# Attention-pooled history recommender with a Dice-activated dense head

A Trainium2 kernel in raw Bass, and a series of changes to it. Each change is traced through the code, then its result is given.

The kernel walks tiles of 128 users, each cut into 32 slots and 16 steps of two slots, with one instruction program per engine and semaphores as the only order between them. The vector engine builds one-hot digit rows in `onehot_hi` (four slots, `n % 4`), and the scalar engine fills rows `HI:HB` of the same slots from `lo_terms` in `lo_rows`. The tensor engine transposes these rows, reads scores through them, and later multiplies them with `scaled_lo` to sum attention weights; the scalar engine copies the PSUM results out, except the scores in `sel`, which the vector engine's `pick` reduces. Small jobs that share the PSUM buffer `misc` run in chosen slots, numbered by `misc_before` and paced by `misc_full` and `misc_copied`. Pool makes digits, splits scores and gathers embedding rows, the sync engine moves tables and sums by DMA, and a dense head runs after the last tile.

## The inputs

The reference program's inputs, by name, type and shape:

~~~text
r_user: int32 [2048, 1]
r_item: int32 [2048, 3]
r_rec_his: int32 [2048, 200, 3]
L0_rec_table_user: float32 [6250, 64]
L0_rec_table_i1: float32 [1000, 32]
L0_rec_table_i2: float32 [1000, 32]
L0_rec_table_i3: float32 [1000, 32]
L0_rec_w_att1: float32 [36, 384]
L0_rec_b_att1: float32 [36]
L0_rec_w_att2: float32 [1, 36]
L0_rec_b_att2: float32 [1]
L0_rec_w1: float32 [200, 256]
L0_rec_b1: float32 [200]
L0_rec_a1: float32 [200]
L0_rec_g1: float32 [200]
L0_rec_be1: float32 [200]
L0_rec_w2: float32 [80, 200]
L0_rec_b2: float32 [80]
L0_rec_a2: float32 [80]
L0_rec_g2: float32 [80]
L0_rec_be2: float32 [80]
L0_rec_w3: float32 [1, 80]
L0_rec_b3: float32 [1]
~~~

## The kernel

This version passes the check below. Parts that the changes do not touch are left out, as marked.

~~~python
from contextlib import ExitStack
import concourse.bass as bass
from concourse import mybir
F32 = mybir.dt.float32
BF16 = mybir.dt.bfloat16
I32 = mybir.dt.int32
U32 = mybir.dt.uint32
ALU = mybir.AluOpType
ACT = mybir.ActivationFunctionType
AX = mybir.AxisListType
FEAT = (1, 2, 0)
def build(nc, r_user, r_item, r_his, table_user, table_i1, table_i2, table_i3, w_att1, b_att1,
          w_att2, b_att2, w1, b1, a1, g1, be1, w2, b2, a2, g2, be2, w3, b3, out):
    B, HIST, NF = r_his.shape
    V, D = table_i1.shape
    VU, DU = table_user.shape
    HID = w_att1.shape[0]
    H1, H2 = w1.shape[0], w2.shape[0]
    tables = (table_i1, table_i2, table_i3)
    E = NF * D
    EPS = 1e-8
    ROUND = 1.5 * 2.0 ** 23
    POS = HIST // 2
    HI, LO = 40, 25
    MID = LO // 2
    FAR = 2.0 ** 100
    HB = HI + 2
    HJ, U = NF * HB, NF * LO
    TILE, HALF = 128, 64
    TILES = B // TILE
    STEPS = 16
    SLOTS = 32
    QUADS = HALF // 2
    MH = H1 // 2
    ROUNDS = ((0, 7), (7, 13), (13, 19), (19, 25))
    assert HI * LO == V and HJ <= 126 and STEPS * 8 == TILE and 2 * POS == HIST
    with ExitStack() as ctx:
        def sb(name, shape, dt=F32):
            return ctx.enter_context(nc.sbuf_tensor(name, shape, dt))
        def pb(name, shape, dt=F32):
            return ctx.enter_context(nc.psum_tensor(name, shape, dt))
        def sem(name):
            return ctx.enter_context(nc.semaphore(name))
# ... lines 44 to 157 left out
        weightsum_in = sem("weightsum_in")
        misc_full = sem("misc_full")
        misc_copied = sem("misc_copied")
        dve_tail = sem("dve_tail")
        dve_tail_pre = sem("dve_tail_pre")
# ... lines 163 to 168 left out
        pe_passed = sem("pe_passed")
        sp_passed = sem("sp_passed")
        item_kept = sem("item_kept")
        out_done = sem("out_done")
        def hi_rows(s4):
            return onehot_hi[:, s4, 0:4 * HJ * 4].rearrange("p (g v c) -> p g v c", v=HB, c=4)
        prologue = (["attw"] + [("tableT", i) for i in range(7)] + ["w1T", "w1uT", "w2T"]
                    + [("digit", 0, 0), ("digit", 1, 0), "item", "query"] + [("scoretab", r, 0) for r in range(4)])
        DIGITS0 = prologue.index(("digit", 1, 0)) + 1
        ITEM0 = prologue.index("item") + 1
        FIN = ["userT", "finish", "layer1"]
        in_slot = {0: ("scoretab", 0, 1), 1: ("scoretab", 1, 1), 2: ("scoretab", 2, 1), 3: ("scoretab", 3, 1),
                   7: ("digit", 0, 1), 8: ("digit", 1, 1), 10: "userT", 11: "finish", 12: "layer1",
                   16: "item", 17: "query", 18: ("scoretab", 0, 0), 19: ("scoretab", 1, 0), 20: ("scoretab", 2, 0), 21: ("scoretab", 3, 0),
                   23: ("digit", 0, 0), 24: ("digit", 1, 0)}
        order = sorted(in_slot)
        PER_TILE = len(order)
        def misc_before(t, slot):
            return t * PER_TILE + (len(prologue) + order.index(slot))
        N_SMALL = 2 * NF + 1 + 3 + 8
        FIRST = 13
        SC_LAG = 5
        ctx.enter_context(nc.allow_non_contiguous_dma(reason="a few hundred weights and ids, loaded once"))
        block = ctx.enter_context(nc.Block())
        @block.sync
        def _(sp):
            def await_ge(signal, value):
                sp.wait_ge(signal, value)
                if not isinstance(value, int):
                    sp.sem_inc(sp_passed, 1)
            his_rows = r_his.rearrange("b l f -> b (l f)")
            sp.dma_start(raw[:, :], his_rows[0:HALF, :]).then_inc(raw_in, 16)
            sp.dma_start(item_ids[:, :, :], r_item.rearrange("(t p) f -> p t f", p=TILE)).then_inc(item_ids_in, 16)
            wsrc = w_att1.rearrange("h (a f e) -> h a f e", a=4, f=NF)
# ... lines 203 to 218 left out
            def load_rows(h):
                await_ge(digits_b_ready, 2 * h)
                sp.dma_start(raw[:, :], his_rows[bass.ds(h * HALF, HALF), :]).then_inc(raw_in, 16)
            def place_scores(t, hb):
                g = 2 * t + hb
                await_ge(scores_split, 4 * g + 4)
                if isinstance(g, int) and g < 2:
                    sp.wait_ge(scoretab_zero, hb + 1)
                else:
                    await_ge(sel_full, 16 * g - 16)
                for j in range(NF):
                    r = slice(j * HB, j * HB + HI)
                    sp.dma_start(scoretab[r, hb, :, :, j * LO:(j + 1) * LO, :].rearrange("p q k l b -> p (q k) (l b)"),
                                 scores_b[r, :, :, :, :].rearrange("p q k l b -> p (q k) (l b)")
                                 ).then_inc(scoretab_in, 16)
            def collect_sums(t, w):
                k = 4 * t + w
                await_ge(wsum_copied, 8 * k + 8)
                if not (isinstance(k, int) and k < 1):
                    await_ge(weightsum_in, NF * 16 * k)
                if w == 0 and not (isinstance(t, int) and t == 0):
                    await_ge(misc_full, misc_before(t, 11) + 1)
                for j in range(NF):
                    r = slice(j * HB, (j + 1) * HB)
                    sp.dma_start(weightsum[r, w, :, :].rearrange("p l b -> p (l b)"),
                                 wsum_ring[r, w % 2, j * LO:(j + 1) * LO, :].rearrange("p l b -> p (l b)")
                                 ).then_inc(weightsum_in, 16)
            def tile(t, last=False):
                load_rows(2 * t + 1)
                if not (isinstance(t, int) and t == 0):
                    collect_sums(t - 1, 3)
                place_scores(t, 1)
                collect_sums(t, 0)
                if not last:
                    load_rows(2 * t + 2)
                collect_sums(t, 1)
                if not last:
                    place_scores(t + 1, 0)
                collect_sums(t, 2)
            place_scores(0, 0)
            tile(0)
            with sp.Fori(1, TILES - 1) as t:
                tile(t)
            tile(TILES - 1, last=True)
            collect_sums(TILES - 1, 3)
            sp.wait_ge(head_copied, 8)
            sp.dma_start(out.rearrange("(o b) -> o b", o=1), probs).then_inc(out_done, 16)
            sp.wait_ge(out_done, 16)
        @block.gpsimd
        def _(pool):
            n_step = [0]
            def await_ge(signal, value):
                pool.wait_ge(signal, value)
                if not isinstance(value, int):
                    pool.sem_inc(pool_passed, 1)
            def chain(ins):
                n_step[0] += 1
                ins.then_inc(pool_step, 1)
                pool.wait_ge(pool_step, n_step[0])
            def make_digits(h):
                await_ge(raw_in, (h + 1) * 16)
                pool.tensor_scalar(raw_f[:, :], raw[:, :], -float(MID), None, ALU.add).then_inc(raw_f_ready, 1)
                await_ge(raw_f_ready, h + 1)
                pool.tensor_scalar(digit_f, raw_f[:, :], 1.0 / LO, ROUND, ALU.mult, ALU.add).then_inc(digit_step, 1)
                await_ge(digit_step, 2 * h + 1)
                pool.tensor_scalar(digits_b[:, 1, :], digit_f, -ROUND, None, ALU.add).then_inc(digits_b_ready, 1)
                await_ge(digits_b_ready, 2 * h + 1)
                pool.tensor_scalar(digit_f, digit_f, -ROUND, float(LO), ALU.add, ALU.mult).then_inc(digit_step, 1)
                await_ge(digit_step, 2 * h + 2)
                pool.tensor_tensor(digits_b[:, 0, :], raw_f[:, :], digit_f, ALU.subtract).then_inc(digits_b_ready, 1)
            def make_keep(n, hb):
                d = [digits[:, hb, k, :, NF - 1, :] for k in range(2)]
                lo = digits[:, hb, 0, :, :, :].rearrange("p q j c -> p (q j) c")
                pool.tensor_tensor(lo_terms[:, hb, :, :, 1, :].rearrange("p q j c -> p (q j) c"), lo, lo, ALU.mult
                                   ).then_inc(lo_terms_ready, 1)
                pool.tensor_tensor(keep[:, hb, :, :], d[0], d[1], ALU.add).then_inc(keep_ready, 1)
                await_ge(keep_ready, 2 * n + 1)
                pool.tensor_scalar(keep[:, hb, :, :], keep[:, hb, :, :], -float(MID), None, ALU.is_gt
                                   ).then_inc(keep_ready, 1)
            def gather_items(t):
                pool.tensor_copy(ids_now[:, 0:NF], ids_u[:, bass.ds(t, 1), 0:NF].rearrange("p o f -> p (o f)")
                                 ).then_inc(ids_ready, 1)
                await_ge(ids_ready, 1 if isinstance(t, int) else 2 * t)
                for j in range(NF):
                    pool.indirect_dma_start(out=item_rows[:, j, :], out_offset=None, in_=tables[FEAT[j]],
                                            in_offset=bass.IndirectOffsetOnAxis(ap=ids_now[:, j:j + 1], axis=0)
                                            ).then_inc(item_rows_in, 16)
            def gather_users(t):
                pool.tensor_copy(ids_now[:, NF:NF + 1], ids_u[:, bass.ds(t, 1), NF:NF + 1].rearrange("p o f -> p (o f)")
                                 ).then_inc(ids_ready, 1)
                await_ge(ids_ready, 2 * TILES if isinstance(t, int) else 2 * t + 3)
                pool.indirect_dma_start(out=user_rows[:, :], out_offset=None, in_=table_user,
                                        in_offset=bass.IndirectOffsetOnAxis(ap=ids_now[:, NF:NF + 1], axis=0)
                                        ).then_inc(user_rows_in, 16)
# ... lines 313 to 336 left out
            def split_scores(copied, g, r):
                k = 4 * g + r
                lo = slice(*ROUNDS[r])
                full, part = scores_f[:, :, lo, :], [scores_b[:, :, i, lo, :] for i in range(3)]
                await_ge(misc_copied, copied)
                pool.tensor_tensor(part[1], full, part[0], ALU.subtract).then_inc(scores_step, 1)
                await_ge(scores_step, 2 * k + 1)
                pool.tensor_tensor(full, full, part[0], ALU.subtract).then_inc(scores_step, 1)
                await_ge(scores_step, 2 * k + 2)
                pool.tensor_tensor(part[2], full, part[1], ALU.subtract).then_inc(scores_split, 1)
            def step(t, n, last=False):
                split(t, n)
                if n in (1, 2, 3, 4):
                    split_scores(misc_before(t, n - 1) + 1, 2 * t + 1, n - 1)
                if n in (10, 11, 12, 13) and not last:
                    split_scores(misc_before(t, n + 8) + 1, 2 * t + 2, n - 10)
                if n == 0:
                    await_ge(misc_full, digit_read(t, 0))
                    make_digits(2 * t + 1)
                if n == 3 and not last:
                    await_ge(misc_full, item_read(t))
                    gather_items(t + 1)
                if n == 5:
                    await_ge(misc_copied, misc_before(t, 8) + 1)
                    make_keep(2 * t + 1, 1)
                if n == 7:
                    if not (isinstance(t, int) and t == 0):
                        await_ge(misc_full, misc_before(t, 10) + 1)
                    gather_users(t)
                if n == 8 and not last:
                    await_ge(misc_full, misc_before(t, 8) + 1)
                    make_digits(2 * t + 2)
                if n == 13 and not last:
                    await_ge(misc_copied, misc_before(t, 24) + 1)
                    make_keep(2 * t + 2, 0)
            def digit_read(t, _):
                return DIGITS0 if isinstance(t, int) and t == 0 else misc_before(t - 1, 24) + 1
            def item_read(t):
                return ITEM0 if isinstance(t, int) and t == 0 else misc_before(t - 1, 16) + 1
            chain(pool.memset(identf[:, :], 0.0))
            chain(pool.affine_select(out=identf[:, :], in_=identf[:, :], compare_op=ALU.not_equal, fill=1.0,
                                     base=0, pattern=[[-1, 128]], channel_multiplier=1))
            pool.tensor_copy(identb[:, :], identf[:, :]).then_inc(const_ready, 1)
            chain(pool.iota(iota_i[:, :, :], pattern=[[1, HI], [0, 4]], base=0, channel_multiplier=0))
            chain(pool.tensor_copy(iota_hi[:, :, :], iota_i[:, :, :]))
            chain(pool.iota(iota_i[:, 0:LO, :], pattern=[[1, LO], [0, 4]], base=-MID, channel_multiplier=0))
            chain(pool.tensor_copy(iota_lo[:, :, :], iota_i[:, 0:LO, :]))
            column = iota_lo[0:HI, :, 0]
            chain(pool.tensor_tensor(far_rows[:, 0, :], column, column, ALU.mult))
            pool.tensor_scalar(far_rows[:, 0, :], far_rows[:, 0, :], -FAR, None, ALU.mult).then_inc(far_made, 1)
            pool.tensor_scalar(far_rows[:, 1, :], column, 2.0 * FAR, None, ALU.mult).then_inc(far_made, 1)
            pool.sem_inc(const_ready, 1)
            await_ge(item_ids_in, 16)
            for c in range(NF + 1):
                rows = V if c < NF else VU
                src = item_ids[:, :, FEAT[c]] if c < NF else user_ids[:, :]
                if c == NF:
                    await_ge(user_ids_in, 16)
# ... lines 395 to 399 left out
            gather_items(0)
            await_ge(misc_copied, DIGITS0)
            make_keep(0, 0)
            for r in range(4):
                split_scores(len(prologue) - 3 + r, 0, r)
            for n in range(2):
                step(0, n)
# ... lines 407 to 412 left out
        def _(pe):
            def await_ge(signal, value):
                pe.wait_ge(signal, value)
                if not isinstance(value, int):
                    pe.sem_inc(pe_passed, 1)
            def hi_columns(s4, q, c):
                return onehot_hi[:, s4, q * HJ * 4 + c:q * HJ * 4 + c + 127 * 4 + 1:4]
            def transpose_hi(t, s):
                k = t * SLOTS + s
                pe.wait_ge(hi_ready, t * STEPS + s // 2 + 1)
                pe.wait_ge(lo_rows_ready, t * STEPS + s // 2 + 1)
                if not (isinstance(k, int) and k < 2):
                    pe.wait_ge(hiT_copied, k - 1)
                for c in range(8):
                    q = (s % 2) * 2 + c // 4
                    mm = pe.transpose(hiT_ps[:, s % 2, c * POS:(c + 1) * POS], hi_columns((s // 2) % 4, q, c % 4),
                                      identb[0:POS, 0:POS])
                mm.then_inc(hiT_full, 1)
# ... lines 431 to 446 left out
            def add_scores(t, s):
                k = t * SLOTS + s
                n = s // 2
                pe.wait_ge(scaled_ready, t * STEPS + n + 1)
                if not (isinstance(k, int) and k < 1):
                    pe.wait_ge(wsum_copied, k)
                for b in range(4):
                    q = (s % 2) * 2 + b // 2
                    for i in range(6):
                        c = (b % 2) * 2 + i // 3
                        mm = pe.matmul(wsum_ps[:, b * U:(b + 1) * U], hi_columns(n % 4, q, c),
                                       scaled_lo[:, n % 2, q, i % 3, :, c], start=(i == 0), stop=(i == 5))
                mm.then_inc(wsum_full, 1)
            def task(what, seq, t):
                if not (isinstance(seq, int) and seq < 1):
                    await_ge(misc_copied, seq)
                name = what if isinstance(what, str) else what[0]
                if name == "attw":
# ... lines 465 to 508 left out
                elif name == "scoretab":
                    r, hb = what[1], what[2]
                    for i, lo in enumerate(range(*ROUNDS[r])):
                        mm = pe.matmul(misc[0:HJ, i * HALF:(i + 1) * HALF], tableT[:, lo, :],
                                       queryT[:, hb * HALF:(hb + 1) * HALF], start=True, stop=True)
                elif name == "finish":
                    await_ge(weightsum_in, (t + 1) * (4 * NF * 16))
                    for lo in range(LO):
                        mm = pe.matmul(misc[0:E, 0:TILE].rearrange("p (w b) -> p w b", w=4),
                                       table_blk[:, lo, :, :].rearrange("p j e -> p (j e)"),
                                       weightsum[0:HJ, :, lo, :], start=(lo == 0), stop=(lo == LO - 1))
                elif name == "userT":
                    await_ge(user_rows_in, (t + 1) * 16)
                    mm = pe.transpose(misc[0:DU, 0:TILE], user_rows[:, :], identf[:, :])
                elif name == "layer1":
                    items = item_now[0:E, :] if isinstance(t, int) and t == TILES - 1 else item_last[:, :]
                    for m in range(2):
                        o = misc[0:MH, m * TILE:(m + 1) * TILE]
                        pe.matmul(o, w1T[:, 0, m, :], items, start=True, stop=False)
                        pe.matmul(o, w1T[:, 1, m, :], browseT[:, :], start=False, stop=False)
                        mm = pe.matmul(o, w1T[0:DU, 2, m, :], userT[:, :], start=False, stop=True)
                mm.then_inc(misc_full, 1)
            def slot(t, s, last=False):
                if s < SLOTS - 1:
                    transpose_hi(t, s + 1)
                elif not last:
                    transpose_hi(t + 1, 0)
                read_scores(t, s)
                if s in in_slot:
                    what = in_slot[s]
                    if what in FIN:
                        if not (isinstance(t, int) and t == 0):
                            task(what, misc_before(t, s), t - 1)
                        else:
                            pe.wait_ge(misc_full, misc_before(t, s))
                            pe.sem_inc(misc_full, 1)
                    elif s < 16:
                        task(what, misc_before(t, s), t)
                    elif not last:
                        task(what, misc_before(t, s), t + 1)
                if s >= SC_LAG:
                    add_scores(t, s - SC_LAG)
                elif not (isinstance(t, int) and t == 0):
                    add_scores(t - 1, s - SC_LAG + SLOTS)
            pe.wait_ge(const_ready, 1)
            pe.wait_ge(far_in, 2 * NF * 16)
            for seq, what in enumerate(prologue):
                task(what, seq, 0)
            transpose_hi(0, 0)
            for s in range(FIRST):
                slot(0, s)
            with pe.Fori(0, TILES - 1) as t:
                for s in range(FIRST, SLOTS + FIRST):
                    slot(t + s // SLOTS, s % SLOTS)
            for s in range(FIRST, SLOTS):
                slot(TILES - 1, s, last=True)
            for s in range(SLOTS - SC_LAG, SLOTS):
                add_scores(TILES - 1, s)
            base = misc_before(TILES - 1, 12) + 1
            for i, what in enumerate(FIN):
                task(what, base + i, TILES - 1)
            for q in range(4):
                pe.wait_ge(y_ready, 2 * q + 2)
                for m in range(2):
                    mm = pe.matmul(sel[0:H2, q, :], w2T[:, m, :], norm1[:, m, q * 512:(q + 1) * 512],
                                   start=(m == 0), stop=(m == 1))
                mm.then_inc(head_full, 1)
            for q in range(4):
                pe.wait_ge(y_ready, 8 + q + 1)
                pe.wait_ge(head_copied, 4)
                pe.matmul(sel[0:1, q, :], w3T[:, :], norm2[:, q * 512:(q + 1) * 512],
                          start=True, stop=True).then_inc(head_full, 1)
        @block.scalar
        def _(act):
# ... lines 583 to 603 left out
            def copy_hiT(t, s):
                k = t * SLOTS + s
                act.wait_ge(hiT_full, k + 1)
                if not (isinstance(k, int) and k < 2):
                    act.wait_ge(sel_full, k - 1)
                act.activation(hiT[:, s % 2, 0:8 * POS], hiT_ps[:, s % 2, 0:8 * POS],
                               ACT.Copy).then_inc(hiT_copied, 1)
            def copy_sums(t, s):
                act.wait_ge(wsum_full, t * SLOTS + s + 1)
                k = t * 4 + s // 8
                if s % 8 == 0 and not (isinstance(k, int) and k < 2):
                    act.wait_ge(weightsum_in, NF * 16 * (k - 1))
                act.activation(wsum_ring[:, (s // 8) % 2, :, 4 * (s % 8):4 * (s % 8) + 4].rearrange("p u b -> p b u"),
                               wsum_ps[:, 0:4 * U].rearrange("p (b u) -> p b u", b=4), ACT.Copy
                               ).then_inc(wsum_copied, 1)
            def task(what, seq, t):
                act.wait_ge(misc_full, seq + 1)
                name = what if isinstance(what, str) else what[0]
                if name == "attw":
                    act.activation(vcol[:, :], misc[0:E, 0:2], ACT.Copy).then_inc(vcol_ready, 1)
                    act.activation(mapq[0:E, E:E + 1], misc[0:E, 0:1], ACT.Copy)
                    ins = act.activation(mapq[E:E + 1, :], misc[E:E + 1, 2:E + 3], ACT.Copy)
                elif name == "tableT":
                    i = what[1]
                    w = min(4, LO - 4 * i)
                    ins = act.activation(tableT[0:E, 4 * i:4 * i + w, :].rearrange("p l h -> p (l h)"),
                                         misc[0:E, 0:w * HJ], ACT.Copy)
                elif name == "w1T":
                    ins = act.activation(w1T[:, 0:2, :, :].rearrange("p g m h -> p (g m h)"), misc[0:E, 0:4 * MH], ACT.Copy)
                elif name == "w1uT":
                    ins = act.activation(w1T[0:DU, 2, :, :].rearrange("p m h -> p (m h)"), misc[0:DU, 0:2 * MH], ACT.Copy)
                elif name == "w2T":
                    ins = act.activation(w2T[:, :, :].rearrange("p m h -> p (m h)"), misc[0:MH, 0:2 * H2], ACT.Copy)
                elif name == "digit":
                    kind, hb = what[1], what[2]
                    for j in range(NF):
                        ins = act.activation(
                            digits[:, hb, kind, :, j, :].rearrange("p q (b c) -> p c q b", c=2),
                            misc_b[0:POS, 2 * j * HALF:(2 * j + 2) * HALF].rearrange("p (c q b) -> p c q b", c=2, b=2),
                            ACT.Copy)
                        if kind == 0:
                            ins = act.activation(
                                lo_terms[:, hb, :, j, 0, :].rearrange("p q (b c) -> p c q b", c=2),
                                misc_b[0:POS, 2 * j * HALF:(2 * j + 2) * HALF].rearrange("p (c q b) -> p c q b", c=2, b=2),
                                ACT.Copy)
                elif name == "item":
                    if not (isinstance(t, int) and t == 0):
                        act.activation(item_last[:, :], item_now[0:E, :], ACT.Copy).then_inc(item_kept, 1)
                        act.wait_ge(item_kept, t)
                    ins = act.activation(item_now[0:E, :], misc[0:E, 0:TILE], ACT.Copy)
                elif name == "query":
                    ins = act.activation(queryT[:, :], misc[0:E + 1, 0:TILE], ACT.Copy)
                elif name == "scoretab":
                    r, hb = what[1], what[2]
                    if r == 0 and not (isinstance(t, int) and t == 0 and hb == 0):
                        act.wait_ge(scoretab_in, (2 * t + hb) * (NF * 16))
                    l0, l1 = ROUNDS[r]
                    src = misc[0:HJ, 0:(l1 - l0) * HALF].rearrange("p (l q b) -> p l q b", l=l1 - l0, b=4)
                    act.activation(scores_f[:, :, l0:l1, :].rearrange("p q l b -> p l q b"), src, ACT.Copy)
                    ins = act.activation(scores_b[:, :, 0, l0:l1, :].rearrange("p q l b -> p l q b"), src, ACT.Copy)
                elif name == "finish":
                    ins = act.activation(browseT[:, :], misc[0:E, 0:TILE], ACT.Copy)
                elif name == "userT":
                    ins = act.activation(userT[:, :], misc[0:DU, 0:TILE], ACT.Copy)
                elif name == "layer1":
                    for m in range(2):
                        ins = act.activation(x1[:, m, bass.ds(t * TILE, TILE)], misc[0:MH, m * TILE:(m + 1) * TILE],
                                             ACT.Identity, bias=par1[:, 0, m:m + 1])
                ins.then_inc(misc_copied, 1)
            def lo_rows(t, n):
                k = t * STEPS + n
                hb, q0 = n // 8, (n % 8) * 4
                if n in (0, 8):
                    act.wait_ge(lo_terms_ready, 2 * t + hb + 1)
                if not (isinstance(k, int) and k < 4):
                    act.wait_ge(wsum_full, 2 * k - 6)
                act.activation(hi_rows(n % 4)[:, :, HI:HB, :].rearrange("p g v c -> p g (v c)"),
                               lo_terms[:, hb, q0:q0 + 4, :, :, :].rearrange("p q j s c -> p (q j) (s c)"), ACT.Copy
                               ).then_inc(lo_rows_ready, 1)
            def slot(t, s, last=False):
                if s < SLOTS - 1:
                    copy_hiT(t, s + 1)
                elif not last:
                    copy_hiT(t + 1, 0)
                if s in in_slot:
                    what = in_slot[s]
                    if what in FIN:
                        if not (isinstance(t, int) and t == 0):
                            task(what, misc_before(t, s), t - 1)
                        else:
                            act.wait_ge(misc_copied, misc_before(t, s))
                            act.sem_inc(misc_copied, 1)
                    elif s < 16:
                        task(what, misc_before(t, s), t)
                    elif not last:
                        task(what, misc_before(t, s), t + 1)
                if s >= SC_LAG:
                    copy_sums(t, s - SC_LAG)
                elif not (isinstance(t, int) and t == 0):
                    copy_sums(t - 1, s - SC_LAG + SLOTS)
                if s % 2 == 0 and s < SLOTS - 2:
                    lo_rows(t, s // 2 + 1)
                elif s % 2 == 0 and not last:
                    lo_rows(t + 1, 0)
            act.wait_ge(blk_zero, 2)
            for seq, what in enumerate(prologue):
                task(what, seq, 0)
            act.wait_ge(small_in, 16 * N_SMALL)
            lo_rows(0, 0)
            copy_hiT(0, 0)
            for s in range(FIRST):
                slot(0, s)
            with act.Fori(0, TILES - 1) as t:
                for s in range(FIRST, SLOTS + FIRST):
                    slot(t + s // SLOTS, s % SLOTS)
            for s in range(FIRST, SLOTS):
                slot(TILES - 1, s, last=True)
            for s in range(SLOTS - SC_LAG, SLOTS):
                copy_sums(TILES - 1, s)
            base = misc_before(TILES - 1, 12) + 1
            for i, what in enumerate(FIN):
                task(what, base + i, TILES - 1)
            act.wait_ge(dve_tail, 1)
            act.activation(dice[0:MH, 0:2, 1], dice[0:MH, 0:2, 0], ACT.Sqrt).then_inc(root_ready, 1)
            act.wait_ge(dve_tail, 2)
            for q in range(4):
                for m in range(2):
                    c = slice(q * 512, (q + 1) * 512)
                    act.activation(gate1[:, m, c], x1[:, m, c], ACT.Sigmoid, bias=dice[0:MH, m, 4:5],
                                   scale=dice[0:MH, m, 3:4])
                    act.activation(norm1[:, m, c], x1[:, m, c], ACT.Identity, bias=dice[0:MH, m, 4:5],
                                   scale=dice[0:MH, m, 3:4]).then_inc(gate_ready, 1)
            for q in range(4):
                act.wait_ge(head_full, q + 1)
# ... lines 738 to 742 left out
            for q in range(4):
                c = slice(q * 512, (q + 1) * 512)
                act.activation(gate2[:, c], x2[:, c], ACT.Sigmoid, bias=dice[0:H2, 2, 4:5], scale=dice[0:H2, 2, 3:4])
                act.activation(norm2[:, c], x2[:, c], ACT.Identity, bias=dice[0:H2, 2, 4:5],
                               scale=dice[0:H2, 2, 3:4]).then_inc(gate_ready, 1)
            for q in range(4):
                act.wait_ge(head_full, 4 + q + 1)
# ... lines 750 to 752 left out
        def _(dve):
            def onehot(t, n, kind):
                k = t * STEPS + n
                hb, q0 = n // 8, (n % 8) * 4
                if n in (0, 8):
                    if isinstance(t, int) and t == 0 and n == 0:
                        dve.wait_ge(misc_copied, DIGITS0)
                    elif n == 0:
                        dve.wait_ge(misc_copied, misc_before(t - 1, 24) + 1)
                    else:
                        dve.wait_ge(misc_copied, misc_before(t, 8) + 1)
                src = digits[:, hb, kind, q0:q0 + 4, :, :]
                if kind == 1:
                    if not (isinstance(k, int) and k < 4):
                        dve.wait_ge(wsum_full, 2 * k - 6)
                    dve.tensor_tensor(hi_rows(n % 4)[:, :, 0:HI, :],
                                      src.rearrange("p q j c -> p (q j) c").unsqueeze(2)
                                      .to_broadcast([POS, 4 * NF, HI, 4]),
                                      iota_hi[:, :, :].unsqueeze(1).to_broadcast([POS, 4 * NF, HI, 4]),
                                      ALU.is_equal).then_inc(hi_ready, 1)
                else:
                    if not (isinstance(k, int) and k < 2):
                        dve.wait_ge(scaled_ready, k - 1)
                    dve.tensor_tensor(onehot_lo[:, n % 2, :, :, :, :].rearrange("p q j v c -> p (q j) v c"),
                                      src.rearrange("p q j c -> p (q j) c").unsqueeze(2)
                                      .to_broadcast([POS, 4 * NF, LO, 4]),
                                      iota_lo[:, :, :].unsqueeze(1).to_broadcast([POS, 4 * NF, LO, 4]),
                                      ALU.is_equal).then_inc(lo_ready, 1)
            def pick(t, s):
                k = t * SLOTS + s
                n = s // 2
                q0 = (s % 2) * 2
                dve.wait_ge(sel_full, k + 1)
                dve.tensor_reduce(score_j[:, n % 2, q0:q0 + 2, :, :].rearrange("p q c j -> p q (c j)"),
                                  sel[0:POS, 2 * (s % 2):2 * (s % 2) + 2, 0:4 * U].rearrange("p q (c v) -> p q c v", v=LO),
                                  AX.X, ALU.max).then_inc(score_ready, 1)
            def scale(t, n):
                k = t * STEPS + n
                dve.wait_ge(lo_ready, k + 1)
                dve.wait_ge(parts_ready, k + 1)
                if not (isinstance(k, int) and k < 2):
                    dve.wait_ge(wsum_full, 2 * k - 2)
                for i in range(3):
                    ins = dve.tensor_tensor(
                        scaled_lo[:, n % 2, :, i, :, :],
                        onehot_lo[:, n % 2, :, :, :, :].rearrange("p q j v c -> p q (j v) c"),
                        parts[:, n % 2, :, i, :].unsqueeze(2).to_broadcast([POS, 4, U, 4]), ALU.mult)
                ins.then_inc(scaled_ready, 1)
            def step(t, n, last=False):
                pick(t, 2 * n)
                pick(t, 2 * n + 1)
                if n < STEPS - 2:
                    onehot(t, n + 2, 1)
                elif not last:
                    onehot(t + 1, n + 2 - STEPS, 1)
                if n > 0:
                    scale(t, n - 1)
                elif not (isinstance(t, int) and t == 0):
                    scale(t - 1, STEPS - 1)
                onehot(t, n, 0)
            dve.memset(w2col[:, :], 0.0).then_inc(dve_tail_pre, 1)
            dve.memset(wd[:, :], 0.0).then_inc(dve_tail_pre, 1)
            dve.wait_ge(dve_tail_pre, 2)
            dve.memset(w2col[:, E:E + 1], 1.0).then_inc(attw_ready, 1)
            dve.memset(table_blk[:, :, :, :], 0.0).then_inc(blk_zero, 1)
            dve.memset(far[:, :], 0.0).then_inc(far_zero, 1)
            dve.wait_ge(far_zero, 1)
            dve.memset(far_rows[:, 2, :], -FAR).then_inc(far_made, 1)
            dve.memset(hiT[:, :, 8 * POS:], 0.0).then_inc(dve_tail_pre, 1)
            dve.memset(onehot_hi[:, :, 4 * HJ * 4:], 0.0).then_inc(dve_tail_pre, 1)
            dve.memset(tableT[E:E + 1, :, :], 0.0).then_inc(dve_tail_pre, 1)
            dve.memset(item_now[E:E + 1, :], 1.0)
# ... lines 825 to 827 left out
            flat = [wa[:, a, :, :].rearrange("p j e -> p (j e)") for a in range(4)]
            dve.tensor_tensor(wd[0:HID, 0:E], flat[1], flat[2], ALU.subtract).then_inc(attw_ready, 1)
            dve.tensor_tensor(flat[0], flat[0], flat[2], ALU.add).then_inc(attw_ready, 1)
            dve.wait_ge(vcol_ready, 1)
            dve.wait_ge(const_ready, 1)
            dve.tensor_scalar(mapq[0:E, 0:E], identf[0:E, 0:E], vcol[:, 1:2], None, ALU.mult).then_inc(mapq_ready, 1)
            for hb in range(2):
                dve.memset(scoretab[:, hb, :, :, :, :].rearrange("p q k u b -> p (q k u b)").bitcast(F32), 0.0
                           ).then_inc(scoretab_zero, 1)
            dve.wait_ge(const_ready, 2)
            onehot(0, 0, 1)
            onehot(0, 1, 1)
            for n in range(3):
                step(0, n)
            with dve.Fori(0, TILES - 1) as t:
                for n in range(3, STEPS + 3):
                    step(t + n // STEPS, n % STEPS)
            for n in range(3, STEPS):
                step(TILES - 1, n, last=True)
            scale(TILES - 1, STEPS - 1)
            tail_n = [5]
            def chain(ins):
                tail_n[0] += 1
                ins.then_inc(dve_tail_pre, 1)
                dve.wait_ge(dve_tail_pre, tail_n[0])
            def moments(x, rows, m0, m1, stage):
                for m in range(m0, m1):
                    for q in range(4):
                        ins = dve.bn_stats(stats[0:rows, m, q, :], x(m)[:, q * 512:(q + 1) * 512])
                chain(ins)
                for m in range(m0, m1):
                    ins = dve.bn_aggr(mv[0:rows, m, :], stats[0:rows, m, :, :].rearrange("p q s -> p (q s)"))
                chain(ins)
                dve.tensor_scalar(dice[0:rows, m0:m1, 0], mv[0:rows, m0:m1, 1], float(B) / (B - 1), EPS,
                                  ALU.mult, ALU.add).then_inc(dve_tail, 1)
            def affine(rows, m0, m1, gamma, beta, alpha):
                d = dice[0:rows, m0:m1, :]
                dve.tensor_scalar(d[:, :, 5], alpha, -1.0, 1.0, ALU.mult, ALU.add)
                chain(dve.reciprocal(d[:, :, 2], d[:, :, 1]))
                chain(dve.tensor_tensor(d[:, :, 3], d[:, :, 2], gamma, ALU.mult))
                chain(dve.tensor_tensor(d[:, :, 6], mv[0:rows, m0:m1, 0], d[:, :, 3], ALU.mult))
                dve.tensor_tensor(d[:, :, 4], beta, d[:, :, 6], ALU.subtract).then_inc(dve_tail, 1)
            dve.wait_ge(misc_copied, misc_before(TILES - 1, 12) + 1 + len(FIN))
            moments(lambda m: x1[:, m, :], MH, 0, 2, 0)
            dve.wait_ge(root_ready, 1)
            affine(MH, 0, 2, par1[:, 2, :], par1[:, 3, :], par1[:, 1, :])
            for q in range(4):
                for m in range(2):
                    c = slice(q * 512, (q + 1) * 512)
                    dve.wait_ge(gate_ready, 2 * q + m + 1)
                    chain(dve.tensor_scalar(gate1[:, m, c], gate1[:, m, c], dice[0:MH, m, 5:6], par1[:, 1, m:m + 1],
                                            ALU.mult, ALU.add))
                    dve.tensor_tensor(norm1[:, m, c], norm1[:, m, c], gate1[:, m, c], ALU.mult).then_inc(y_ready, 1)
            dve.wait_ge(head_copied, 4)
            moments(lambda m: x2, H2, 2, 3, 1)
# ... lines 883 to 889 left out
_INS = ['r_user', 'r_item', 'r_rec_his', 'L0_rec_table_user', 'L0_rec_table_i1', 'L0_rec_table_i2',
# ... lines 891 to 893 left out
def kernel(**inputs):
# ... lines 895 to 899 left out
    for name in _INS:
        a = np.ascontiguousarray(inputs[name])
        arrays[f"in_{name}_dram"] = a
        args.append(nc.dram_tensor(f"in_{name}_dram", a.shape, mybir.dt.from_np(a.dtype), kind="ExternalInput").ap())
    rows = inputs["r_user"].shape[0]
    out = nc.dram_tensor("out_0_dram", (rows,), F32, kind="ExternalOutput").ap()
    build(nc, *args, out)
    r = run_bass_kernel_spmd(nc, [arrays], core_ids=[0])
    return r.results[0]["out_0_dram"]
~~~

## The check

Each version is built for the chip and then run in the instruction-level simulator with its race detector on. The run must end, and the outputs must be finite and agree with the reference within bounds. A version can fail by a data race (a PSUM bank conflict among them), a semaphore race, a deadlock, NaN or inf, wrong values, a read of memory that it has not written, or a refusal by the build. The simulator fills memory that was never written with NaN and refuses most reads of bytes that still belong to an earlier tile.

## Change 1, to the kernel above

~~~diff
--- before.py
+++ after.py
@@ -187,7 +187,7 @@
             return t * PER_TILE + (len(prologue) + order.index(slot))
         N_SMALL = 2 * NF + 1 + 3 + 8
         FIRST = 13
-        SC_LAG = 5
+        SC_LAG = 3
         ctx.enter_context(nc.allow_non_contiguous_dma(reason="a few hundred weights and ids, loaded once"))
         block = ctx.enter_context(nc.Block())
         @block.sync
@@ -685,6 +685,10 @@
                     copy_hiT(t, s + 1)
                 elif not last:
                     copy_hiT(t + 1, 0)
+                if s % 2 and s < SLOTS - 3:
+                    lo_rows(t, s // 2 + 2)
+                elif s % 2 and not last:
+                    lo_rows(t + 1, s // 2 + 2 - STEPS)
                 if s in in_slot:
                     what = in_slot[s]
                     if what in FIN:
@@ -701,15 +705,12 @@
                     copy_sums(t, s - SC_LAG)
                 elif not (isinstance(t, int) and t == 0):
                     copy_sums(t - 1, s - SC_LAG + SLOTS)
-                if s % 2 == 0 and s < SLOTS - 2:
-                    lo_rows(t, s // 2 + 1)
-                elif s % 2 == 0 and not last:
-                    lo_rows(t + 1, 0)
             act.wait_ge(blk_zero, 2)
             for seq, what in enumerate(prologue):
                 task(what, seq, 0)
             act.wait_ge(small_in, 16 * N_SMALL)
             lo_rows(0, 0)
+            lo_rows(0, 1)
             copy_hiT(0, 0)
             for s in range(FIRST):
                 slot(0, s)
@@ -799,17 +800,17 @@
                         parts[:, n % 2, :, i, :].unsqueeze(2).to_broadcast([POS, 4, U, 4]), ALU.mult)
                 ins.then_inc(scaled_ready, 1)
             def step(t, n, last=False):
-                pick(t, 2 * n)
                 pick(t, 2 * n + 1)
-                if n < STEPS - 2:
-                    onehot(t, n + 2, 1)
+                for ahead, kind in ((2, 1), (1, 0)):
+                    if n < STEPS - ahead:
+                        onehot(t, n + ahead, kind)
+                    elif not last:
+                        onehot(t + 1, n + ahead - STEPS, kind)
+                if n < STEPS - 1:
+                    pick(t, 2 * n + 2)
                 elif not last:
-                    onehot(t + 1, n + 2 - STEPS, 1)
-                if n > 0:
-                    scale(t, n - 1)
-                elif not (isinstance(t, int) and t == 0):
-                    scale(t - 1, STEPS - 1)
-                onehot(t, n, 0)
+                    pick(t + 1, 0)
+                scale(t, n)
             dve.memset(w2col[:, :], 0.0).then_inc(dve_tail_pre, 1)
             dve.memset(wd[:, :], 0.0).then_inc(dve_tail_pre, 1)
             dve.wait_ge(dve_tail_pre, 2)
@@ -837,14 +838,15 @@
             dve.wait_ge(const_ready, 2)
             onehot(0, 0, 1)
             onehot(0, 1, 1)
-            for n in range(3):
+            onehot(0, 0, 0)
+            pick(0, 0)
+            for n in range(2):
                 step(0, n)
             with dve.Fori(0, TILES - 1) as t:
-                for n in range(3, STEPS + 3):
+                for n in range(2, STEPS + 2):
                     step(t + n // STEPS, n % STEPS)
-            for n in range(3, STEPS):
+            for n in range(2, STEPS):
                 step(TILES - 1, n, last=True)
-            scale(TILES - 1, STEPS - 1)
             tail_n = [5]
             def chain(ins):
                 tail_n[0] += 1
~~~

The change lowers `SC_LAG` to 3, issues `lo_rows` one step earlier in odd slots, and reorders `pick`, `onehot` and `scale` within the vector engine's `step`. Two things are to be checked: whether the waits of `pick(t, 2 * n + 2)`, `scale(t, n)` and `add_scores` can always be met without a cycle, and whether `lo_rows` runs exactly once per step, in step order.

Step n on the vector engine runs `pick(t, 2 * n + 1)`, two `onehot` calls, `pick(t, 2 * n + 2)`, then `scale(t, n)`. With `SC_LAG = 3`, tensor-engine slot s reads scores before `add_scores(t, s - 3)`. Through slot 2n+2 the sums reach only 2n-1 and need `scale(t, n - 1)`, issued one step earlier, so `pick(t, 2 * n + 2)` depends on nothing behind it. `scale(t, n)` awaits `wsum_full` 2k-2, raised in slot 2n, and parts for which both picks are already issued. `add_scores(t, 2 * n)`, in slot 2n+3, awaits that `scale` and `copy_sums` of 2n-1 from scalar slot 2n+2. No cycle closes.

The prologue calls `lo_rows` for steps 0 and 1. Odd slots 1 to 27 then give steps 2 to 15, and slots 29 and 31 give the next tile's steps 0 and 1; the even-slot calls are deleted and `last` omits the final pair. Each step runs once, in order. Its `wsum_full` wait, 2k-6, is raised in tensor slot 2k-4, while the call stands in scalar slot 2k-3. Steps 0 and 8 also await `lo_terms_ready`, raised by `make_keep` after the copies of slots 24 and 8, ahead of their calls in slots 29 and 13.

Verdict: it passes the check.

Result: the version passed the check.

## Change 2, to the kernel above

~~~diff
--- before.py
+++ after.py
@@ -701,15 +701,12 @@
                     copy_sums(t, s - SC_LAG)
                 elif not (isinstance(t, int) and t == 0):
                     copy_sums(t - 1, s - SC_LAG + SLOTS)
-                if s % 2 == 0 and s < SLOTS - 2:
-                    lo_rows(t, s // 2 + 1)
-                elif s % 2 == 0 and not last:
-                    lo_rows(t + 1, 0)
             act.wait_ge(blk_zero, 2)
             for seq, what in enumerate(prologue):
                 task(what, seq, 0)
             act.wait_ge(small_in, 16 * N_SMALL)
             lo_rows(0, 0)
+            lo_rows(0, 1)
             copy_hiT(0, 0)
             for s in range(FIRST):
                 slot(0, s)
~~~

The change removes the `lo_rows` calls from the scalar engine's `slot` and adds `lo_rows(0, 1)` before the first `copy_hiT`. Two things are to be checked: whether `lo_rows_ready` reaches `t * STEPS + s // 2 + 1` for every `transpose_hi`, and whether rows `HI:HB` of `onehot_hi` hold the current step's `lo_terms` each time a slot is reused.

`lo_rows` ends in `.then_inc(lo_rows_ready, 1)`, and its only remaining calls are `lo_rows(0, 0)` and `lo_rows(0, 1)` ahead of the first `copy_hiT`. The semaphore therefore stops at 2. `transpose_hi` for slots 0 to 3 awaits 1, 1, 2 and 2 and passes. In tensor slot 3, `transpose_hi(0, 4)` awaits `t * STEPS + s // 2 + 1`, which is 3.

The tensor engine stands there with four transposes done, so `hiT_full` is 4. The scalar engine reaches `copy_hiT(0, 4)` in its slot 3, which awaits `hiT_full` 5. Nothing queued behind that wait raises `lo_rows_ready` either, so neither engine moves. The vector engine's `pick(0, 3)` awaits `sel_full` 4, but `read_scores(0, 3)` is called after the stuck transpose. The sync engine cannot reach its `head_copied` count. This is a deadlock.

At the second place, slots 2 and 3 would never receive rows `HI:HB`, and step 4 would find step 0's `lo_terms` in slot 0. That is a second fault, but the wait for 3 precedes the first such read, so the deadlock is met first.

Verdict: it deadlocks.

Result: the version deadlocked.

~~~text
DeadlockException: Deadlock detected!
simulate(): machine quiescent with 17 timeline(s) still parked — deadlock:
  core 0 I-1688: parked on SemWait { wait: SyncWait { sync_type: semaphore, id: 124, ant_name: Some("lo_rows_ready"), wait_mode: sem_ge_imm, wait_value: Some(3), wait_reg: None }, receive_overhead_ns: 12 }
  core 0 I-411: parked on SemWait { wait: SyncWait { sync_type: semaphore, id: 129, ant_name: Some("score_ready"), wait_mode: sem_ge_imm, wait_value: Some(4), wait_reg: None }, receive_overhead_ns: 35 }
  core 0 I-413: parked on DeviceAcquire { device: Engine { engine: Pool, component: WAIT_STAGE }, role: OTHER, parts: DeviceParts { mask: 65535, mode: 0 } }
  core 0 I-415: parked on DeviceAcquire { device: Engine { engine: Pool, component: WAIT_STAGE }, role: OTHER, parts: DeviceParts { mask: 65535, mode: 0 } }
[cut]
~~~

## Change 3, on top of change 1

~~~diff
--- before.py
+++ after.py
@@ -178,15 +178,18 @@
         ITEM0 = prologue.index("item") + 1
         FIN = ["userT", "finish", "layer1"]
         in_slot = {0: ("scoretab", 0, 1), 1: ("scoretab", 1, 1), 2: ("scoretab", 2, 1), 3: ("scoretab", 3, 1),
-                   7: ("digit", 0, 1), 8: ("digit", 1, 1), 10: "userT", 11: "finish", 12: "layer1",
+                   4: "userT", 5: "finish", 6: "layer1", 7: ("digit", 0, 1), 8: ("digit", 1, 1),
                    16: "item", 17: "query", 18: ("scoretab", 0, 0), 19: ("scoretab", 1, 0), 20: ("scoretab", 2, 0), 21: ("scoretab", 3, 0),
                    23: ("digit", 0, 0), 24: ("digit", 1, 0)}
         order = sorted(in_slot)
         PER_TILE = len(order)
         def misc_before(t, slot):
-            return t * PER_TILE + (len(prologue) + order.index(slot))
+            k = order.index(slot)
+            if isinstance(t, int) and t == 0 and slot < 4:
+                return len(prologue) + k
+            return t * PER_TILE + (len(prologue) - len(FIN) + k)
         N_SMALL = 2 * NF + 1 + 3 + 8
-        FIRST = 13
+        FIRST = 7
         SC_LAG = 3
         ctx.enter_context(nc.allow_non_contiguous_dma(reason="a few hundred weights and ids, loaded once"))
         block = ctx.enter_context(nc.Block())
@@ -237,7 +240,7 @@
                 if not (isinstance(k, int) and k < 1):
                     await_ge(weightsum_in, NF * 16 * k)
                 if w == 0 and not (isinstance(t, int) and t == 0):
-                    await_ge(misc_full, misc_before(t, 11) + 1)
+                    await_ge(misc_full, misc_before(t, 5) + 1)
                 for j in range(NF):
                     r = slice(j * HB, (j + 1) * HB)
                     sp.dma_start(weightsum[r, w, :, :].rearrange("p l b -> p (l b)"),
@@ -356,13 +359,13 @@
                 if n == 3 and not last:
                     await_ge(misc_full, item_read(t))
                     gather_items(t + 1)
+                if n == 4:
+                    if not (isinstance(t, int) and t == 0):
+                        await_ge(misc_full, misc_before(t, 4) + 1)
+                    gather_users(t)
                 if n == 5:
                     await_ge(misc_copied, misc_before(t, 8) + 1)
                     make_keep(2 * t + 1, 1)
-                if n == 7:
-                    if not (isinstance(t, int) and t == 0):
-                        await_ge(misc_full, misc_before(t, 10) + 1)
-                    gather_users(t)
                 if n == 8 and not last:
                     await_ge(misc_full, misc_before(t, 8) + 1)
                     make_digits(2 * t + 2)
@@ -539,9 +542,6 @@
                     if what in FIN:
                         if not (isinstance(t, int) and t == 0):
                             task(what, misc_before(t, s), t - 1)
-                        else:
-                            pe.wait_ge(misc_full, misc_before(t, s))
-                            pe.sem_inc(misc_full, 1)
                     elif s < 16:
                         task(what, misc_before(t, s), t)
                     elif not last:
@@ -564,7 +564,7 @@
                 slot(TILES - 1, s, last=True)
             for s in range(SLOTS - SC_LAG, SLOTS):
                 add_scores(TILES - 1, s)
-            base = misc_before(TILES - 1, 12) + 1
+            base = misc_before(TILES - 1, 8) + 1
             for i, what in enumerate(FIN):
                 task(what, base + i, TILES - 1)
             for q in range(4):
@@ -681,22 +681,19 @@
                                lo_terms[:, hb, q0:q0 + 4, :, :, :].rearrange("p q j s c -> p (q j) (s c)"), ACT.Copy
                                ).then_inc(lo_rows_ready, 1)
             def slot(t, s, last=False):
+                if s % 2 and s < SLOTS - 3:
+                    lo_rows(t, s // 2 + 2)
+                elif s % 2 and not last:
+                    lo_rows(t + 1, s // 2 + 2 - STEPS)
                 if s < SLOTS - 1:
                     copy_hiT(t, s + 1)
                 elif not last:
                     copy_hiT(t + 1, 0)
-                if s % 2 and s < SLOTS - 3:
-                    lo_rows(t, s // 2 + 2)
-                elif s % 2 and not last:
-                    lo_rows(t + 1, s // 2 + 2 - STEPS)
                 if s in in_slot:
                     what = in_slot[s]
                     if what in FIN:
                         if not (isinstance(t, int) and t == 0):
                             task(what, misc_before(t, s), t - 1)
-                        else:
-                            act.wait_ge(misc_copied, misc_before(t, s))
-                            act.sem_inc(misc_copied, 1)
                     elif s < 16:
                         task(what, misc_before(t, s), t)
                     elif not last:
@@ -721,7 +718,7 @@
                 slot(TILES - 1, s, last=True)
             for s in range(SLOTS - SC_LAG, SLOTS):
                 copy_sums(TILES - 1, s)
-            base = misc_before(TILES - 1, 12) + 1
+            base = misc_before(TILES - 1, 8) + 1
             for i, what in enumerate(FIN):
                 task(what, base + i, TILES - 1)
             act.wait_ge(dve_tail, 1)
@@ -800,16 +797,13 @@
                         parts[:, n % 2, :, i, :].unsqueeze(2).to_broadcast([POS, 4, U, 4]), ALU.mult)
                 ins.then_inc(scaled_ready, 1)
             def step(t, n, last=False):
+                pick(t, 2 * n)
                 pick(t, 2 * n + 1)
                 for ahead, kind in ((2, 1), (1, 0)):
                     if n < STEPS - ahead:
                         onehot(t, n + ahead, kind)
                     elif not last:
                         onehot(t + 1, n + ahead - STEPS, kind)
-                if n < STEPS - 1:
-                    pick(t, 2 * n + 2)
-                elif not last:
-                    pick(t + 1, 0)
                 scale(t, n)
             dve.memset(w2col[:, :], 0.0).then_inc(dve_tail_pre, 1)
             dve.memset(wd[:, :], 0.0).then_inc(dve_tail_pre, 1)
@@ -839,7 +833,6 @@
             onehot(0, 0, 1)
             onehot(0, 1, 1)
             onehot(0, 0, 0)
-            pick(0, 0)
             for n in range(2):
                 step(0, n)
             with dve.Fori(0, TILES - 1) as t:
@@ -869,7 +862,7 @@
                 chain(dve.tensor_tensor(d[:, :, 3], d[:, :, 2], gamma, ALU.mult))
                 chain(dve.tensor_tensor(d[:, :, 6], mv[0:rows, m0:m1, 0], d[:, :, 3], ALU.mult))
                 dve.tensor_tensor(d[:, :, 4], beta, d[:, :, 6], ALU.subtract).then_inc(dve_tail, 1)
-            dve.wait_ge(misc_copied, misc_before(TILES - 1, 12) + 1 + len(FIN))
+            dve.wait_ge(misc_copied, misc_before(TILES - 1, 8) + 1 + len(FIN))
             moments(lambda m: x1[:, m, :], MH, 0, 2, 0)
             dve.wait_ge(root_ready, 1)
             affine(MH, 0, 2, par1[:, 2, :], par1[:, 3, :], par1[:, 1, :])
~~~

The change moves the `FIN` tasks to slots 4 to 6, drops their tile-0 placeholder increments, renumbers `misc_before`, and shifts `gather_users`, `lo_rows` and `pick`. Two things are to be checked: whether each `split_scores` with a register `t` of zero starts after its `scores_f` copy, and whether `finish` at slot 5 can obtain its `weightsum_in` count without a cycle of waits.

The prologue holds 19 tasks. With a register `t` of zero, `misc_before(t, n - 1) + 1` gives 18, 19 and 20 for n = 2, 3, 4, while the copies of slots 1, 2 and 3 raise `misc_copied` to 21, 22 and 23. That wait alone does not cover these copies. Pool's `step` first calls `split(t, n)`, the user of the scores that `pick(t, 2 * n + 1)` signals through `score_ready`, and those picks await the reads of tensor slots 5, 7 and 9. Ahead of them the tensor engine passes `await_ge(misc_copied, seq)` with 21 in slot 2, 22 in slot 3 and 23 in slot 7. Each `split_scores` thus follows its copy.

`finish` in slot 5 of tile t awaits `weightsum_in` 192t, four collections of 48 per tile. The last, `collect_sums(t - 1, 3)`, awaits `wsum_copied` 32t, raised by `copy_sums(t - 1, 31)` in scalar slot 2 after `add_scores(t - 1, 31)` in tensor slot 2. `load_rows(2 * t + 1)`, ahead of it, needs digits from Pool step 8 of tile t-1. `collect_sums(t, 0)`, which awaits `finish`, is queued behind it. No cycle closes.

Verdict: it passes the check.

Result: the version passed the check.
